# A change to a kernel

A Trainium2 kernel in raw Bass. Each change is traced through the code before it is run; then its result is given, and at the end why.

## The inputs

From the reference program:

~~~python
kernel_name = 'mk_flamingo_gated_d2_seqx_r8_0950f6'
~~~

The reference program's inputs, by name, type and shape:

~~~text
x: float32 [64, 128, 128]
ctx_1024: float32 [64, 77, 128]
mask_BxS2_if1: int32 [64, 77]
g_xattn: float32 [2]
g_ffn: float32 [2]
L0_xattn_W: float32 [128, 128]
L0_xattn_diagonal: float32 [128]
L0_ffn_gate_w: float32 [8, 128]
L0_ffn_wg: float32 [8, 128, 176]
L0_ffn_wu: float32 [8, 128, 176]
L0_ffn_wd: float32 [8, 176, 128]
L0_ffn_swg: float32 [128, 352]
L0_ffn_swu: float32 [128, 352]
L0_ffn_swd: float32 [352, 128]
L1_xattn_qkv_w: float32 [384, 128]
L1_xattn_qkv_b: float32 [384]
L1_xattn_sa_out_w: float32 [128, 128]
L1_xattn_sa_out_b: float32 [128]
L1_xattn_in_proj_w: float32 [384, 128]
L1_xattn_in_proj_b: float32 [384]
L1_xattn_mha_out_w: float32 [128, 128]
L1_xattn_mha_out_b: float32 [128]
L1_xattn_lin1_w: float32 [512, 128]
L1_xattn_lin1_b: float32 [512]
L1_xattn_lin2_w: float32 [128, 512]
L1_xattn_lin2_b: float32 [128]
L1_xattn_ln1_g: float32 [128]
L1_xattn_ln1_b: float32 [128]
L1_xattn_ln2_g: float32 [128]
L1_xattn_ln2_b: float32 [128]
L1_xattn_ln3_g: float32 [128]
L1_xattn_ln3_b: float32 [128]
L1_ffn_w1: float32 [512, 128]
L1_ffn_conv_w: float32 [512, 1, 3]
L1_ffn_conv_b: float32 [512]
L1_ffn_w2: float32 [128, 512]
~~~

## The kernel

This version passes the check below. Parts that the changes do not touch are left out, as marked.

~~~python
import math
from contextlib import ExitStack
import concourse.bass as bass
from concourse import mybir
from concourse.alu_op_type import AluOpType as ALU
ACT = mybir.ActivationFunctionType
AX = mybir.AxisListType
F32 = mybir.dt.float32
F32R = mybir.dt.float32r
BF16 = mybir.dt.bfloat16
I32 = mybir.dt.int32
U32 = mybir.dt.uint32
P = 128
GB = 4
# ... lines 15 to 27 left out
def flamingo_gated(nc, x, ctx_tokens, mask, g_xattn, g_ffn, W, diagonal, gate_w, wg, wu, wd, swg, swu, swd,
# ... lines 29 to 31 left out
    B, S, D = x.shape
# ... lines 33 to 38 left out
    def sem(name):
        s = nc.alloc_semaphore(name=name)
        sems_of_phase.append(s)
        return s
# ... lines 43 to 48 left out
    def bank(stack, name, dt=F32, width=512):
        return stack.enter_context(nc.psum_tensor(name, [P, width], dt))
    with top:
        X = sb(top, "X", [P, B, D])
# ... lines 53 to 65 left out
        E, _, INTER = wg.shape
# ... lines 67 to 73 left out
        TT, TC, RW = 4 * P, 4, D + 1
        CAP = B * S + TT
        TILES = 2 * B * S // TT + E
        QUADS = TILES // 4
        SPARE = E * CAP
        assert TILES == 4 * QUADS and QUADS > 2
        ROUND = 1.5 * 2.0 ** 23
        xs = nc.dram_tensor("routed_rows", [SPARE + TT, RW], F32).ap()
        ys = nc.dram_tensor("routed_out", [TILES * TT, D], F32).ap()
        kd = nc.dram_tensor("context_keys", [NG, P, GB * M], F32).ap()
        vd = nc.dram_tensor("context_values", [NG, M, GB * D], F32).ap()
        homes = sb(top, "homes", [P, 2, B], I32)
# ... lines 86 to 113 left out
        def load_experts_weights(sp):
            sp.dma_start(gwn[:, :], gate_w).then_inc(router_loaded, 16)
            for k, (w, ws) in enumerate(((wg, swg), (wu, swu))):
                sp.dma_start(wsn[:, k, 0:SH], ws).then_inc(up_loaded, 16)
                for at, part in ((k * P, slice(0, P)), (V0 + k * RB, slice(P, INTER))):
# ... lines 119 to 130 left out
        def load_layer1_weights(sp):
            def col(dst, src):
                sp.dma_start(dst, src.rearrange("(c a) -> c a", a=1)).then_inc(layer_loaded, 16)
            def row(i, src):
                sp.dma_start(rows_bc[:, i, :], src.partition_broadcast(P)).then_inc(layer_loaded, 16)
# ... lines 136 to 150 left out
            for i, src in enumerate((sa_out_b, mha_out_b, ln3_b, ln1_g, ln1_b, ln2_g, ln2_b, lin2_b, ln3_g)):
                row(i, src)
# ... lines 153 to 160 left out
        def norm_sems(tag):
            return [sem(f"{tag}_{what}") for what in ("stats", "step", "moments", "eps", "rstd", "normed")]
# ... lines 163 to 167 left out
        def norm_moments(v, g, slot, src, tiles, sems):
            stt, sums, diff, diff2, mean, var, _, _ = (t[:, slot] for t in tiles)
            stats, step, moments, _, _, _ = sems
            for b in range(GB):
                i = v.bn_stats(stt[:, b, :], src(b))
            i.then_inc(stats, 1)
            v.wait_ge(stats, g + 1)
            v.tensor_tensor(diff, stt[:, :, 1], stt[:, :, 4], ALU.subtract)
            v.tensor_tensor(sums, stt[:, :, 1:3], stt[:, :, 4:6], ALU.add).then_inc(step, 1)
# ... lines 177 to 181 left out
            v.scalar_tensor_tensor(out=var, in0=sums[:, :, 1], scalar=1.0 / D, in1=diff2,
                                   op0=ALU.mult, op1=ALU.add).then_inc(moments, 1)
        def norm_apply(v, g, slot, src, dst, tiles, sems):
            mean, rstd_t = tiles[4], tiles[7]
            v.wait_ge(sems[4], g + 1)
            for b in range(GB):
                i = v.tensor_scalar(dst(b), src(b), mean[:, slot, b:b + 1], rstd_t[:, slot, b:b + 1],
                                    ALU.subtract, ALU.mult)
            i.then_inc(sems[5], 1)
        def fold_sems(tag):
            return [sem(f"{tag}_{what}") for what in ("stats", "step", "moments", "eps", "rstd", "shift", "normed")]
        def fold_tiles(stack, tag):
            return norm_tiles(stack, tag) + (sb(stack, f"{tag}_shift", [P, 2, GB]),)
        def fold_moments(v, g, slot, src, tiles, sems):
            stt, sums, diff, diff2, negmean, var = (t[:, slot] for t in tiles[:6])
            stats, step, moments = sems[:3]
            for b in range(GB):
                i = v.bn_stats(stt[:, b, :], src(b))
            i.then_inc(stats, 1)
            v.wait_ge(stats, g + 1)
            v.tensor_tensor(diff, stt[:, :, 1], stt[:, :, 4], ALU.subtract)
            v.tensor_tensor(sums, stt[:, :, 1:3], stt[:, :, 4:6], ALU.add).then_inc(step, 1)
# ... lines 204 to 208 left out
            v.scalar_tensor_tensor(out=var, in0=sums[:, :, 1], scalar=1.0 / D, in1=diff2,
                                   op0=ALU.mult, op1=ALU.add).then_inc(moments, 1)
        def fold_pool(pool, g, slot, tiles, sems):
            negmean, var, vareps, rstd_t, shift_t = (t[:, slot, :] for t in tiles[4:])
            _, _, moments, eps, rstd, shift, normed = sems
            pool.wait_ge(moments, g + 1)
# ... lines 215 to 221 left out
        def fold_apply(act, g, slot, src, dst, tiles, sems):
            rstd_t, shift_t = tiles[7], tiles[8]
            act.wait_ge(sems[5], g + 1)
            for b in range(GB):
                i = act.activation(dst(b), src(b), ACT.Identity, bias=shift_t[:, slot, b:b + 1],
                                   scale=rstd_t[:, slot, b:b + 1])
            i.then_inc(sems[6], 1)
        def lean_sems(tag):
            return [sem(f"{tag}_{what}") for what in ("stats", "pair", "moments", "rstd", "shift", "normed")]
        def lean_tiles(stack, tag):
# ... lines 232 to 241 stand in the diff
            for b in range(GB):
                i = v.bn_aggr(mv[:, b, :], stt[:, b, :])
            i.then_inc(pair, 1)
            v.wait_ge(pair, g + 1)
            if g >= 2:
                v.wait_ge(normed, g - 1)
            v.tensor_scalar(negmean, mv[:, :, 0], -1.0, None, ALU.mult)
            v.tensor_scalar(vareps, mv[:, :, 1], LN_EPS, None, ALU.add).then_inc(moments, 1)
        def lean_pool(pool, g, slot, tiles, sems):
            _, _, vareps, rstd_t, shift_t, negmean = (t[:, slot] for t in tiles)
            _, _, moments, rstd, shift, _ = sems
            pool.wait_ge(moments, g + 1)
# ... lines 254 to 256 left out
        def lean_apply(act, g, slot, src, dst, tiles, sems):
            rstd_t, shift_t = tiles[3], tiles[4]
            act.wait_ge(sems[4], g + 1)
            for b in range(GB):
                i = act.activation(dst(b), src(b), ACT.Identity, bias=shift_t[:, slot, b:b + 1],
                                   scale=rstd_t[:, slot, b:b + 1])
            i.then_inc(sems[5], 1)
        def norm_pool(pool, g, slot, tiles, sems):
            var, vareps, rstd_t = tiles[5], tiles[6], tiles[7]
            _, _, moments, eps, rstd, normed = sems
            pool.wait_ge(moments, g + 1)
# ... lines 268 to 272 left out
        with ExitStack() as st:
# ... lines 274 to 327 left out
            def over_groups(eng, first, second, group, last):
                def prepare(p):
                    first(0, 0, 0)
                    first(1, 0, 1)
# ... lines 332 to 338 left out
                last(NG - 1, 1)
            with nc.Block() as block:
                @block.sync
                def _(sp):
# ... lines 343 to 346 left out
                    def load(g, p, slot):
# ... lines 348 to 352 left out
                        sp.dma_start(X[:, bass.ds(b0, GB), :], x[bass.ds(b0, GB), :, :].rearrange("b s d -> s b d"))\
# ... lines 354 to 399 left out
                def _(pe):
# ... lines 401 to 463 left out
                    def last(g, slot):
                        probsT(g, slot)
                        attend(g, PAIRS - 1, slot)
                    over_groups(pe, transposes, projections, group, last)
                @block.scalar
                def _(act):
# ... lines 470 to 488 left out
                    def first(g, p, slot):
# ... lines 490 to 519 left out
                    over_groups(act, first, relu, group, copy_probsT)
                @block.vector
                def _(v):
                    def x_of(g, b):
                        return X[:, bass.ds(g * GB + b, 1), :].rearrange("p a d -> p (a d)")
                    def moments(g, p, slot):
                        v.wait_ge(x_loaded[slot], 16 * (p + 1))
                        norm_moments(v, g, slot, lambda b: x_of(g, b), ln, lnA)
# ... lines 528 to 531 left out
                    def first(g, p, slot):
                        moments(g, p, slot)
# ... lines 534 to 540 left out
                    def maxima(g, slot):
# ... lines 542 to 549 left out
                        v.tensor_reduce(mx[:, slot, :], sc[:, slot, :, :], AX.X, ALU.max, negate=True)\
# ... lines 551 to 568 left out
                    def group(g, slot, nxt, nxt2, prv, p):
                        if nxt2 is not None:
                            moments(nxt2, p + 1, slot)
# ... lines 572 to 580 left out
                    def last(g, slot):
                        inverse(g, slot)
                        residual(g, slot)
                    over_groups(v, first, scaled_relu, group, last)
        end_phase()
        with ExitStack() as st:
            SLOTS = 3
            rows = [min(P, SH - j * P) for j in range(ST)]
            DOWN_PARTS = [(slice(0, ST - 1), P), (slice(ST - 1, ST), rows[ST - 1])]
# ... lines 590 to 608 left out
            zeros = sb(st, "b_zeros", [P, TC * RW])
# ... lines 610 to 656 left out
            end_i = sb(st, "b_end_i", [P, E], I32)
            xt = xnw[:, :, :, :, :].rearrange("p s c b d -> p (s c) b d")
            wt = sb(st, "b_wt", [P, 4, TC])
            yw = sb(st, "b_yw", [P, 2, TC, D])
# ... lines 661 to 672 left out
            zeros_ready = sem("b_zeros_ready")
            tri_step = sem("b_tri_step")
            tri_ready = sem("b_tri_ready")
            hx_zero = sem("b_hx_zeroed")
            gwT_done = sem("b_gwT_done")
            gwt_ready = sem("b_gwt_ready")
            gwh_ready = sem("b_gwh_ready")
            gwl_ready = sem("b_gwl_ready")
            sup_h = sem("b_shared_up_upper")
            sup_l = sem("b_shared_up_lower")
            sdn_h = sem("b_shared_down_upper")
            sdn_l = sem("b_shared_down_lower")
# ... lines 685 to 690 stand in the diff
            c_done, c_ready = sem("b_ctxT_done"), sem("b_ctxT_ready")
            k_done, k_ready, k_stored = sem("b_keys_done"), sem("b_keys_ready"), sem("b_keys_stored")
            v_done, v_ready, v_stored = sem("b_values_done"), sem("b_values_ready"), sem("b_values_stored")
            normed = lnB[-1]
            xc_ready = sem("b_rows_copied")
            xT_done = sem("b_xT_done")
            xh_ready = sem("b_xh_ready")
            xl_ready = sem("b_xl_ready")
            lg_done = sem("b_logits_done")
# ... lines 700 to 722 left out
            table_ready = sem("b_table_ready")
            padded = sem("b_pads_zeroed")
# ... lines 725 to 753 left out
            DOWN_ORDER = (0, 1, 2)
            def on(g):
                return 0 <= g < NG
            with nc.Block() as block:
                @block.sync
                def _(sp):
# ... lines 760 to 769 left out
                        sp.wait_ge(v_ready, g + 1)
                        sp.dma_start(vd[g, :, :], vs[:, :, :].rearrange("m b d -> m (b d)")).then_inc(v_stored, 16)
                    for i in (1, 2):
                        sp.dma_start(nat[:, 2 + i, :], in_proj_w[i * D:(i + 1) * D, :]).then_inc(kv_loaded, 16)
                    sp.dma_start(cols[:, 2:3], in_proj_b[D:2 * D].rearrange("(c a) -> c a", a=1)).then_inc(kv_loaded, 16)
                    load_context(0)
                    load_context(1)
                    load_layer1_weights(sp)
                    for g in range(NG):
                        store_keys(g)
# ... lines 780 to 785 stand in the diff
                        if later(t, 4):
                            sp.wait_ge(tx_done, t - 3)
                            sp.wait_ge(twt, t - 3)
                        sp.dma_start(xt[:, i, :, :].rearrange("p c d -> p (c d)"),
                                     xs[bass.ds(source_of(t), TT), :].rearrange("(p c) d -> p (c d)", c=TC))\
                          .then_inc(t_loaded[i], 16)
                    def store(t, i):
# ... lines 793 to 806 stand in the diff
                    sp.wait_ge(xT_done, NG)
                    sp.wait_ge(k_stored, 16 * NG)
                    sp.wait_ge(v_stored, 16 * NG)
                    for t in range(3):
                        load(t, 0, t)
                    def body(q):
                        for i in range(4):
                            t = 4 * q + i
                            if exists(t + 3):
                                load(t + 3, q if i == 0 else q + 1, (i + 3) % 4)
# ... lines 817 to 824 left out
                def _(pe):
# ... lines 826 to 834 left out
                    def logits(g):
# ... lines 836 to 842 left out
                        for b in range(GB):
                            cols = slice(b * P, (b + 1) * P)
# ... lines 845 to 857 left out
                    def up(g, j):
                        n, m, s = ST * g + j, rows[j], g % 2
                        cols = slice(j * P, j * P + m)
# ... lines 861 to 873 left out
                    def down(g, j):
                        n, m = ST * g + j, rows[j]
                        first, final = j == DOWN_ORDER[0], j == DOWN_ORDER[-1]
                        pe.wait_ge(hh_ready, n + 1)
                        pe.wait_ge(hl_ready, n + 1)
                        if first:
# ... lines 880 to 883 left out
                        pe.matmul(psY[:, :], dsh[0:m, j, :], hl[0:m, j, :], start=first, stop=False)
# ... lines 885 to 911 left out
                    def values(g):
# ... lines 913 to 915 left out
                        elif g >= 1:
# ... lines 917 to 949 left out
                    def tile_x(t, q, i):
# ... lines 951 to 953 left out
                        for c in range(TC):
# ... lines 955 to 990 left out
                    def tile_yT(t):
# ... lines 992 to 994 left out
                        for c in range(TC):
# ... lines 996 to 1019 left out
                def _(act):
                    def x_of(g, b):
                        return X[:, g * GB + b, :]
# ... lines 1023 to 1065 left out
                    def shared_up_upper():
                        act.wait_ge(up_loaded, 96)
                        for j in range(ST):
                            cols = slice(j * P, j * P + rows[j])
                            act.activation(wsh[:, :, cols], wsn[:, :, cols], ACT.Copy).then_inc(sup_h, 1)
                    def shared_down_upper():
                        act.wait_ge(down_loaded, 80)
                        for tiles, m in DOWN_PARTS:
                            i = act.activation(dsh[0:m, tiles, :], dsn[0:m, tiles, :], ACT.Copy)
# ... lines 1075 to 1183 left out
                def _(pool):
# ... lines 1185 to 1199 left out
                    def fill():
                        pool.memset(zeros[:, :], 0.0).then_inc(zeros_ready, 1)
                        pool.wait_ge(zeros_ready, 1)
                        for i in range(2):
                            k = pool.tensor_copy(hx[:, i, :], zeros[:, 0:GT])
                        k.then_inc(hx_zero, 1)
                    def scatter(g, c):
# ... lines 1207 to 1210 left out
                        for b in range(GB):
                            pool.indirect_dma_start(
                                out=xs, out_offset=bass.IndirectOffsetOnAxis(
                                    ap=slots[:, c, g * GB + b:g * GB + b + 1], axis=0),
# ... lines 1215 to 1242 left out
                    pool.wait_ge(table_ready, 1)
# ... lines 1244 to 1247 left out
                def _(v):
                    def x_of(g, b):
                        return X[:, g * GB + b, :]
                    def moments(g):
                        lean_moments(v, g, g % 2, lambda b: x_of(g, b), ln, lnB)
# ... lines 1253 to 1291 left out
                    def places(g):
# ... lines 1293 to 1302 left out
                        v.tensor_reduce(sf[:, :, g * GB:(g + 1) * GB], pk[:, :, :, :], AX.X, ALU.add).then_inc(bstep, 1)
# ... lines 1304 to 1327 left out
                    def add_y(g):
                        v.wait_ge(yb_done, g + 1)
                        xg = X[:, g * GB:(g + 1) * GB, :].rearrange("p b d -> p (b d)")
                        v.tensor_tensor(xg, psB[:, :], xg, ALU.add).then_inc(x_ready, 1)
                    def expert_lower(e):
                        v.wait_ge(eup_h, e + 1)
                        v.tensor_tensor(wel[:, e, 0:V0 + R1], wel[:, e, 0:V0 + R1].bitcast(F32),
                                        weh[:, e, 0:V0 + R1].bitcast(F32), ALU.subtract)
                        v.tensor_tensor(d0l[:, e, :], d0l[:, e, :].bitcast(F32), d0h[:, e, :].bitcast(F32),
                                        ALU.subtract)
                        v.tensor_tensor(dx1[0:R0, e, :], d1n[0:R0, e, :], dx2[0:R0, e, :].bitcast(F32),
# ... lines 1339 to 1345 stand in the diff
                                        ALU.mult, ALU.add).then_inc(tstep, 1)
                        v.wait_ge(tstep, 2)
                        v.tensor_scalar(cr[:, :], cq[:, :], ROUND, None, ALU.add).then_inc(tstep, 1)
                        v.wait_ge(tstep, 3)
                        v.tensor_scalar(nt[:, :], cr[:, :], ROUND, None, ALU.subtract).then_inc(tstep, 1)
                        v.wait_ge(tstep, 4)
                        v.tensor_tensor(cp[:, :, :], upto[:, :, :], nt[:, :].unsqueeze(1).broadcast_to([P, E, E]),
                                        ALU.mult).then_inc(tstep, 1)
                        v.wait_ge(tstep, 5)
                        v.tensor_reduce(cum[:, :], cp[:, :, :], AX.X, ALU.add).then_inc(tstep, 1)
# ... lines 1356 to 1362 left out
                        v.tensor_reduce(et[:, :], cmp_[:, :, :], AX.X, ALU.add).then_inc(tstep, 1)
                        v.wait_ge(tstep, 8)
                        v.tensor_reduce(stt_[:, :], cmn[:, :, :], AX.X, ALU.add).then_inc(tstep, 1)
                        v.tensor_scalar(exp_i[:, :], et[:, :], E - 1.0, None, ALU.min)
                        v.wait_ge(tstep, 9)
                        v.scalar_tensor_tensor(out=ra[:, :], in0=stt_[:, :], scalar=-float(TT), in1=row_f[:, :],
# ... lines 1369 to 1373 left out
                        v.tensor_scalar(src_i[:, :], rowx[:, :], float(SPARE), None, ALU.min).then_inc(table_ready, 1)
                    def packed_rows():
                        v.tensor_scalar(step_of[:, :], nt[:, 0:E - 1], float(TT), -float(CAP), ALU.mult, ALU.add)
# ... lines 1377 to 1386 left out
                        v.tensor_reduce(moved[:, :, :], overs[:, :, :, :], AX.X, ALU.add).then_inc(hstep, 1)
# ... lines 1388 to 1390 left out
                        v.tensor_copy(homes[:, :, :], movedx[:, :, :])
                    def constants():
                        v.wait_ge(gwT_done, 1)
                        v.tensor_copy(gwt[:, :], psL[:, 0:E]).then_inc(gwt_ready, 1)
                        v.wait_ge(gwh_ready, 1)
                        v.tensor_tensor(gw2[:, E:2 * E], gwt[:, :], gw2[:, 0:E].bitcast(F32), ALU.subtract)\
                         .then_inc(gwl_ready, 1)
                        v.wait_ge(consts_i, 1)
                        v.tensor_copy(iota8[:, :], iota_i[:, :])
                        v.tensor_copy(base8[:, :], base_i[:, :])
                        v.tensor_copy(run[:, 0, :], base_i[:, :])
                        v.tensor_copy(tile_f[:, :], tile_i[:, :])
                        v.tensor_scalar(row_f[:, :], tile_i[:, :], float(TT), None, ALU.mult)
                        v.tensor_scalar(hg[:, 0:1], gates[:, 2:3], 0.5, None, ALU.mult).then_inc(wstep, 1)
                        v.tensor_scalar(hg[:, 1:2], gates[:, 2:3], -0.5, None, ALU.mult).then_inc(wstep, 1)
                        v.memset(kk[:, GB * E:], 0.0).then_inc(consts_f, 1)
                    def shared_up_lower():
                        for j in range(ST):
                            cols = slice(j * P, j * P + rows[j])
# ... lines 1410 to 1412 left out
                    def shared_down_lower():
                        v.wait_ge(sdn_h, 1)
                        for tiles, m in DOWN_PARTS:
                            i = v.tensor_tensor(dsl[0:m, tiles, :], dsn[0:m, tiles, :],
                                                dsh[0:m, tiles, :].bitcast(F32), ALU.subtract)
                        i.then_inc(sdn_l, 1)
                    def group(k):
# ... lines 1420 to 1423 left out
                        if on(k):
                            moments(k)
                        if k == 0:
                            constants()
# ... lines 1428 to 1481 left out
                    def tile_weighted(t, q, i):
# ... lines 1483 to 1486 left out
                        v.tensor_tensor(yw[:, i % 2, :, :], psB[:, :].rearrange("p (c d) -> p c d", c=TC),
                                        wt[:, i, :].unsqueeze(2).broadcast_to([P, TC, D]), ALU.mult)\
# ... lines 1489 to 1531 left out
        step = sem("d_prepare_step")
        ones_ready = sem("d_ones_ready")
        sums_done = sem("d_sums_done")
# ... lines 1535 to 1539 left out
        with ExitStack() as st:
# ... lines 1541 to 1565 left out
            yr = sb(st, "c_yr", [P, 2, 2, GB, D])
# ... lines 1567 to 1601 left out
            lns = [lean_tiles(st, f"c_ln{i}") for i in range(4)]
            psS = st.enter_context(nc.psum_tensor("c_psS", [P, 2, 512], F32))
# ... lines 1604 to 1619 left out
            kbd_loaded = [sem("c_kbd_loaded_even"), sem("c_kbd_loaded_odd")]
            vp_loaded = [sem("c_vp_loaded_even"), sem("c_vp_loaded_odd")]
            sems = [lean_sems(f"c_ln{i}") for i in range(4)]
            n0_ready, n1_ready, n2_ready, n3_ready = (s[-1] for s in sems)
# ... lines 1624 to 1635 left out
            xr_first = sem("c_first_routed_added")
            xr_ready = sem("c_routed_added")
            tp_done, tp_ready = sem("c_probsT_done"), sem("c_probsT_ready")
            pv_done, pvc_ready, ca_ready = sem("c_pv_done"), sem("c_pv_copied"), sem("c_ca_ready")
            out_done, y2_ready = sem("c_out_done"), sem("c_y2_ready")
            t2_done, t2_ready = sem("c_t2_done"), sem("c_t2_ready")
            l1_done = sem("c_lin1_done")
            l1_ready = sem("c_lin1_ready")
            l2_done, y3_ready = sem("c_lin2_done"), sem("c_y3_ready")
            r1_ready, r2_ready = sem("c_r1_ready"), sem("c_r2_ready")
# ... lines 1646 to 1651 stand in the diff
            am = sb(st, "d_am", [P, GB])
            asc = sb(st, "d_asc", [P, GB])
            ais = sb(st, "d_ais", [P, GB])
            xh = sb(st, "d_xh", [P, 2, GB, P + 2], F32R)
            xl = sb(st, "d_xl", [P, 2, GB, P + 2], F32R)
            sl, hz = (kbd[:, i, :, :].rearrange("p b k -> p (b k)")[:, 0:GB * HW].rearrange("p (b k) -> p b k", b=GB)
                      for i in range(2))
            hq, hqT = (vp[:, i, :, :, :, :].rearrange("p b k c d -> p (b k c d)")[:, 0:GB * HW // 2].bitcast(BF16)
                       for i in range(2))
            hq = hq.rearrange("p (b k) -> p b k", b=GB)
# ... lines 1662 to 1702 left out
            def before(step, g, slot, b, lag):
                if b >= lag:
                    step(g, slot, b - lag)
                elif later(g, 1):
                    step(g - 1, 1 - slot, b - lag + GB)
            L1_PLACE = {0: 1, 1: 2, 2: 3, 3: 4}
            def on(g):
                return 0 <= g < NG
            def bcast(t):
                return t[:, :].unsqueeze(1).broadcast_to([P, GB, D])
            with nc.Block() as block:
                @block.sync
                def _(sp):
# ... lines 1716 to 1737 left out
                    def store(g):
                        sp.wait_ge(dx_ready, g + 1)
                        sp.dma_start(out[bass.ds(g * GB, GB), :, :].rearrange("b s d -> s b d"),
                                     X[:, bass.ds(g * GB, GB), :]).then_inc(out_stored, 16)
# ... lines 1742 to 1745 left out
                def _(pe):
# ... lines 1747 to 1767 left out
                    def four(dst, src, idn):
                        for b in range(GB):
                            i = pe.transpose(dst(b), src(b), idn)
# ... lines 1771 to 1773 left out
                    def t0(g):
# ... lines 1775 to 1777 left out
                        elif g >= 1:
# ... lines 1779 to 1794 left out
                    def scores(g, b):
# ... lines 1796 to 1801 left out
                        for k in range(2):
                            half = slice(k * P // 2, (k + 1) * P // 2)
                            i = pe.matmul(psS[:, k, 0:HB], qT[half, slot, b * P:(b + 1) * P],
                                          kbd[half, slot, b, k * HB:(k + 1) * HB], start=True, stop=True)
# ... lines 1806 to 1857 left out
                    def lin1(g, f):
                        if f == 0:
                            pe.wait_ge(t2_ready, g + 1)
                        elif f == 1:
# ... lines 1862 to 1870 left out
                    def lin2(g, half):
                        if half == 0:
# ... lines 1873 to 1875 left out
                        for b in (2 * half, 2 * half + 1):
# ... lines 1877 to 1879 left out
                        if half == 1:
                            i.then_inc(l2_done, 1)
                    def weight_sums():
                        pe.wait_ge(ones_ready, 1)
                        pe.wait_ge(prepv, 1)
                        pe.matmul(psS[:, 0, 0:2], ones[:, :], asum[:, :], start=True, stop=True)\
                          .then_inc(sums_done, 1)
# ... lines 1887 to 1898 left out
                    def group(k):
# ... lines 1900 to 1915 left out
                        if k == 1:
                            weight_sums()
# ... lines 1918 to 2007 left out
                def _(act):
# ... lines 2009 to 2039 left out
                    def apply(i, g, src, dst):
                        lean_apply(act, g, g % 2, src, dst, lns[i], sems[i])
                    def apply0(g):
                        if g >= 1:
                            act.wait_ge(t0_done, g)
                        apply(0, g, lambda b: X[:, g * GB + b, :], lambda b: xn[:, b, :])
# ... lines 2046 to 2175 left out
                    def d_group(g, slot, nxt, nxt2):
                        for b in range(GB):
# ... lines 2178 to 2180 left out
                            elif later(g, 1):
# ... lines 2182 to 2193 left out
                    for k in range(NG + 3):
                        group(k)
                    over_groups(act, d_group, d_tail)
                @block.gpsimd
                def _(pool):
                    def fetch(c, g, half):
                        if g >= 2:
                            pool.wait_ge(xr_ready, g - 1)
                        for b in (2 * half, 2 * half + 1):
# ... lines 2203 to 2209 stand in the diff
                            pool.wait_ge(y2_ready, g - 1)
                        pool.tensor_tensor(r1[:, g % 2, :, :], n1[:, :, :], bcast(rows_bc[:, G1, :]), ALU.mult)\
                            .then_inc(r1_ready, 1)
                    def residual2(g):
                        pool.wait_ge(n2_ready, g + 1)
                        if g >= 1:
                            pool.wait_ge(y3_ready, g)
                        pool.tensor_tensor(r2[:, :, :], n2[:, :, :], bcast(rows_bc[:, G2, :]), ALU.mult)\
                            .then_inc(r2_ready, 1)
                    def last(g):
                        pool.wait_ge(n3_ready, g + 1)
                        if later(g, 1):
                            pool.wait_ge(x_ready, g)
                        pool.tensor_tensor(o3[:, :, :], n3[:, :, :], bcast(g3), ALU.mult).then_inc(o3_ready, 1)
                        pool.wait_ge(o3_ready, g + 1)
                        pool.tensor_tensor(o3[:, :, :], o3[:, :, :], bcast(b3), ALU.add).then_inc(o3b_ready, 1)
# ... lines 2226 to 2233 stand in the diff
                        if on(k):
                            fetch(0, k, 0)
                        if on(k - 1):
                            norm(0, k - 1)
                        if on(k - 5):
                            last(k - 5)
                        if k == 4:
                            pads()
                        if on(k):
                            fetch(1, k, 0)
                        if on(k - 3):
                            norm(2, k - 3)
                        if k == NG + 2:
                            d_norm(1, 1)
                        if on(k):
                            fetch(0, k, 1)
                        if on(k - 1):
                            norm(1, k - 1)
                        if on(k - 3):
# ... lines 2253 to 2258 stand in the diff
                            residual1(k - 1)
                    def constants():
                        pool.memset(pr[:, :, HM:HM + 1], 0.0).then_inc(pads_zeroed, 1)
                        pool.memset(ones[:, :], 1.0)
                        pool.memset(ones_bf[:, :], 1.0)
                        pool.memset(big[:, :], BIG).then_inc(ones_ready, 1)
                    def pads():
                        pool.memset(xh[:, :, :, :].bitcast(F32), 0.0)
                        pool.memset(xl[:, :, :, :].bitcast(F32), 0.0).then_inc(d_padded, 1)
                    def d_norm(g, slot):
# ... lines 2269 to 2275 left out
                        for b in range(GB):
                            i = pool.tensor_scalar(dxn[:, b, :], X[:, g * GB + b, :], negmean[:, b:b + 1],
                                                   rstd_t[:, b:b + 1], ALU.add, ALU.mult)
                        i.then_inc(dnormed, 1)
                    def d_group(g, slot, nxt, nxt2):
                        if nxt2 is not None:
                            d_norm(nxt2, slot)
                        if later(g, 1) is False:
                            last(NG - 1)
                    for k in range(NG + 4):
                        group(k)
                    over_groups(pool, d_group, lambda: None)
                @block.vector
                def _(v):
                    def x_of(g, b):
                        return X[:, bass.ds(g * GB + b, 1), :].rearrange("p a d -> p (a d)")
# ... lines 2292 to 2305 stand in the diff
                        v.tensor_scalar(bvb[:, i, :], ident[:, :], 0.0, cols[:, c:c + 1], ALU.mult, ALU.add)\
                         .then_inc(rowsum_step, 1)
                    v.wait_ge(rowsum_step, 2)
                    v.sem_inc(bvb_ready, 1)
                    v.tensor_tensor(r1b0, rows_bc[:, B1, :], rows_bc[:, MHO, :], ALU.add).then_inc(rowsum_step, 1)
                    v.tensor_tensor(rb[:, 1, :], rows_bc[:, B2, :], rows_bc[:, L2B, :], ALU.add).then_inc(rowsum_step, 1)
                    v.tensor_scalar(g3[:, :], rows_bc[:, 8, :], gates[:, 1:2], None, ALU.mult)
                    v.tensor_scalar(b3[:, :], rows_bc[:, 2, :], gates[:, 1:2], None, ALU.mult)
                    v.wait_ge(wT_ready, 5)
                    v.tensor_scalar(qg[:, :], tr[:, 2, :], cols[:, 4:5], None, ALU.mult)
# ... lines 2316 to 2328 left out
                    v.sem_inc(consts_ready, 1)
# ... lines 2330 to 2356 left out
                    def moments1(g):
                        v.wait_ge(y1_ready, g + 1)
                        moments(1, g, lambda b: y1[:, b, :])
                    def biggest(g, b):
                        s4 = psS[:, :, 0:HB].rearrange("p k (h m) -> p k h m", m=M)
                        v.wait_ge(s_done, GB * g + b + 1)
                        v.tensor_reduce(mx[:, b % 2, :].rearrange("p (k h) -> p k h", k=2), s4, AX.X, ALU.max)\
# ... lines 2364 to 2372 left out
                    def sums(g, b):
# ... lines 2374 to 2377 left out
                        v.tensor_reduce(sm[:, b % 2, :], pr[:, b % 2, 0:HM].rearrange("p (h m) -> p h m", h=H), AX.X,
# ... lines 2379 to 2399 left out
                    def moments2(g):
                        v.wait_ge(y2_ready, g + 1)
                        moments(2, g, lambda b: y2[:, b, :])
# ... lines 2403 to 2409 left out
                    def moments3(g):
                        v.wait_ge(y3_ready, g + 1)
                        moments(3, g, lambda b: y3[:, b, :])
                    def add_x(g):
                        v.wait_ge(o3b_ready, g + 1)
                        xg = X[:, bass.ds(g * GB, GB), :].rearrange("p b d -> p (b d)")
                        v.tensor_tensor(xg, xg, o3[:, :, :].rearrange("p b d -> p (b d)"), ALU.add).then_inc(x_ready, 1)
                    def weight_sums():
                        v.wait_ge(ffn_loaded, 64)
                        for i, w in enumerate((w1n, w2n)):
# ... lines 2420 to 2432 stand in the diff
                                                  rmean[:, i:i + 1], BIG, ALU.mult, ALU.add)
                        ins.then_inc(step, 1)
                        v.wait_ge(step, 3)
                        v.tensor_scalar(ta[:, :, :], ta[:, :, :], BIG, 1.0, ALU.subtract, ALU.min).then_inc(step, 1)
                        v.wait_ge(step, 4)
                        v.tensor_scalar(ta[:, :, :], ta[:, :, :], -1.0, None, ALU.max).then_inc(step, 1)
                        v.wait_ge(step, 5)
                    def tap_weights():
                        for k in range(TAPS):
# ... lines 2442 to 2459 left out
                    def lower_weights():
                        for k in range(TAPS):
                            v.wait_ge(wkh_ready, k + 1)
                            v.tensor_tensor(wkl[:, k, :], psPrep[k], wkh[:, k, :].bitcast(F32), ALU.subtract)\
                             .then_inc(wkl_ready, 1)
                    def group(k):
                        if on(k - 2):
                            biggest(k - 2, 0)
                            below_biggest(k - 2, 0)
# ... lines 2469 to 2477 stand in the diff
                            d_moments(1, 1)
                        if on(k - 2):
                            biggest(k - 2, 1)
                        if on(k - 3):
                            normalise(k - 3)
                        if k == NG + 2:
                            x_max(0)
                            token_scale(0)
                        if on(k - 2):
                            below_biggest(k - 2, 1)
# ... lines 2488 to 2491 left out
                        if k == NG + 2:
                            quantise(0)
                        if on(k - 2):
                            inverses(k - 2, 0)
                            biggest(k - 2, 2)
                            below_biggest(k - 2, 2)
                        if on(k - 4):
                            third_sum(k - 4)
                        if on(k - 1):
# ... lines 2501 to 2506 stand in the diff
                        if on(k - 2):
                            sums(k - 2, 1)
                        if on(k - 4):
                            moments3(k - 4)
                        if k == NG + 2:
                            lower_weights()
                        if on(k - 2):
                            inverses(k - 2, 1)
                            biggest(k - 2, 3)
                            sums(k - 2, 2)
                            below_biggest(k - 2, 3)
                            inverses(k - 2, 2)
                        if on(k - 5):
                            add_x(k - 5)
# ... lines 2521 to 2527 stand in the diff
                    def d_moments(g, slot):
                        lean_moments(v, g, slot, lambda b: d_x_of(g, b), dln, lnD)
                    def x_max(g):
                        v.wait_ge(dnormed, g + 1)
                        v.tensor_reduce(am[:, :], dxn[:, :, :], AX.X, ALU.max, apply_absolute_value=True)\
                         .then_inc(am_ready, 1)
                    def token_scale(g):
                        v.wait_ge(am_ready, g + 1)
                        v.tensor_scalar(ais[:, :], am[:, :], 1e-5, 1.0 / QMAX, ALU.max, ALU.mult).then_inc(ais_ready, 1)
# ... lines 2537 to 2553 left out
                    def hidden_scale(g, b, slot):
                        n = GB * g + b
                        v.wait_ge(sl_ready, n + 1)
                        v.tensor_reduce(hm[:, b:b + 1], sl[:, b, :], AX.X, ALU.max, apply_absolute_value=True)\
# ... lines 2558 to 2583 left out
                    def d_group(g, slot, nxt, nxt2):
                        for b in range(GB):
                            if b >= 1:
                                hidden_round(g, b - 1)
                            elif later(g, 1):
# ... lines 2589 to 2598 left out
                            if b == 1 and later(g, 1):
                                hidden_factor(g - 1, 1 - slot)
                            if b == 2 and later(g, 1):
                                final(g - 1, 1 - slot)
                            if b == 3 and nxt2 is not None:
                                x_max(nxt2)
                            if later(g, 1) is False and b == 3:
                                add_x(NG - 1)
                                v.wait_ge(x_ready, NG)
                    def d_tail():
# ... lines 2609 to 2614 stand in the diff
                    x_max(1)
                    token_scale(1)
                    quantise(1)
                    third_sum(NG - 1)
                    moments3(NG - 1)
                    add_x(NG - 2)
                    over_groups(v, d_group, d_tail)
_INS = ['x', 'ctx_1024', 'mask_BxS2_if1', 'g_xattn', 'g_ffn', 'L0_xattn_W', 'L0_xattn_diagonal',
        'L0_ffn_gate_w', 'L0_ffn_wg', 'L0_ffn_wu', 'L0_ffn_wd', 'L0_ffn_swg', 'L0_ffn_swu', 'L0_ffn_swd',
        'L1_xattn_qkv_w', 'L1_xattn_qkv_b', 'L1_xattn_sa_out_w', 'L1_xattn_sa_out_b',
# ... lines 2625 to 2642 left out
~~~

## The check

Each version is built for the chip and then run in the instruction-level simulator with its race detector on. The run must end, and the outputs must be finite and agree with the reference within bounds. A version can fail by a data race, a semaphore race, a deadlock, NaN or inf, wrong values, a read of memory that it has not written, or a refusal by the build. The simulator fills memory that was never written with NaN and refuses most reads of bytes that still belong to an earlier tile.

## Change 1, to the kernel above

~~~diff
--- before.py
+++ after.py
@@ -232,10 +232,10 @@
             return (sb(stack, f"{tag}_stats", [P, 2, GB, 6]), sb(stack, f"{tag}_mv", [P, 2, GB, 2]),
                     sb(stack, f"{tag}_vareps", [P, 2, GB]), sb(stack, f"{tag}_rstd", [P, 2, GB]),
                     sb(stack, f"{tag}_shift", [P, 2, GB]), sb(stack, f"{tag}_negmean", [P, 2, GB]))
-        def lean_moments(v, g, slot, src, tiles, sems):
+        def lean_moments(v, g, slot, src, tiles, sems, first=0):
             stt, mv, vareps, _, _, negmean = (t[:, slot] for t in tiles)
             stats, pair, moments, _, _, normed = sems
-            for b in range(GB):
+            for b in range(first, GB):
                 i = v.bn_stats(stt[:, b, :], src(b))
             i.then_inc(stats, 1)
             v.wait_ge(stats, g + 1)
@@ -685,6 +685,7 @@
             eup_h = sem("b_expert_upper")
             eup_l = sem("b_expert_lower")
             lnB = lean_sems("b_ln")
+            end_ready = sem("b_ends_ready")
             kv_loaded = sem("b_key_weights_loaded")
             wkvT_done, wkvT_ready = sem("b_key_weights_T_done"), sem("b_key_weights_T_ready")
             ctx_loaded = [sem("b_ctx_loaded_even"), sem("b_ctx_loaded_odd")]
@@ -780,6 +781,10 @@
                         store_values(g)
                         if g + 2 < NG:
                             load_context(g + 2)
+                        if g == 3:
+                            sp.wait_ge(zeros_ready, 1)
+                            sp.dma_start(xs[SPARE:SPARE + TT, :].rearrange("(p c) d -> p (c d)", c=TC), zeros[:, :])\
+                              .then_inc(padded, 16)
                     def source_of(t):
                         return sp.value_load(src_i[0:1, bass.ds(t, 1)], min_val=0, max_val=SPARE)
                     def load(t, q, i):
@@ -793,14 +798,12 @@
                         sp.wait_ge(tyw, t + 1)
                         sp.dma_start(ys[bass.ds(t * TT, TT), :].rearrange("(p c) d -> p (c d)", c=TC),
                                      yw[:, i % 2, :, :].rearrange("p c d -> p (c d)")).then_inc(t_stored[i % 2], 16)
-                    sp.wait_ge(zeros_ready, 1)
-                    sp.wait_ge(table_ready, 1)
+                    sp.wait_ge(end_ready, 1)
                     for e in range(E):
                         end = sp.value_load(end_i[0:1, e:e + 1], min_val=0, max_val=SPARE - TT)
                         sp.dma_start(xs[bass.ds(end, TT), :].rearrange("(p c) d -> p (c d)", c=TC), zeros[:, :])\
                           .then_inc(padded, 16)
-                    sp.dma_start(xs[SPARE:SPARE + TT, :].rearrange("(p c) d -> p (c d)", c=TC), zeros[:, :])\
-                      .then_inc(padded, 16)
+                    sp.wait_ge(table_ready, 1)
                     sp.wait_ge(padded, 16 * (E + 1))
                     for s in range(SLOTS):
                         sp.wait_ge(scattered[s], 16 * 2 * GB * len(range(s, NG, SLOTS)))
@@ -1339,7 +1342,7 @@
                                         ALU.subtract).then_inc(eup_l, 1)
                     def table():
                         last = run[:, NG % 2, :]
-                        v.tensor_copy(end_i[:, :], last)
+                        v.tensor_copy(end_i[:, :], last).then_inc(end_ready, 1)
                         v.tensor_tensor(cnt[:, :], last, base8[:, :], ALU.subtract).then_inc(tstep, 1)
                         v.wait_ge(tstep, 1)
                         v.tensor_scalar(cq[:, :], cnt[:, :], 1.0 / TT, (TT - 1.0) / TT - 0.5 + 0.5 / TT,
@@ -1646,6 +1649,8 @@
             o3_ready, o3b_ready = sem("c_o3_product"), sem("c_o3_ready")
             x_ready = sem("c_x_ready")
             got = [sem("c_routed_even"), sem("c_routed_odd")]
+            got_first = sem("c_routed_first_half")
+            first_step = sem("c_first_half_added")
             TQ_LAG = 2
             O_LAG = 3
             dxn, za, zb, xq = (yr[:, i // 2, i % 2, :, :] for i in range(4))
@@ -2203,7 +2208,8 @@
                             pool.indirect_dma_start(
                                 out=yr[:, g % 2, c, b, :], out_offset=None, in_=ys,
                                 in_offset=bass.IndirectOffsetOnAxis(
-                                    ap=homes[:, c, g * GB + b:g * GB + b + 1], axis=0)).then_inc(got[g % 2], 16)
+                                    ap=homes[:, c, g * GB + b:g * GB + b + 1], axis=0))\
+                                .then_inc(got_first if g == 0 and half == 0 else got[g % 2], 16)
                     def residual1(g):
                         pool.wait_ge(n1_ready, g + 1)
                         if g >= 2:
@@ -2226,8 +2232,6 @@
                     def norm(i, g):
                         lean_pool(pool, g, g % 2, lns[i], sems[i])
                     def group(k):
-                        if k == 0:
-                            constants()
                         if k == NG + 2:
                             pool.wait_ge(xr_ready, NG)
                             d_norm(0, 0)
@@ -2253,6 +2257,8 @@
                             residual2(k - 3)
                         if on(k):
                             fetch(1, k, 1)
+                        if k == 0:
+                            constants()
                         if on(k - 4):
                             norm(3, k - 4)
                         if on(k - 1):
@@ -2292,14 +2298,32 @@
                     def moments(i, g, src):
                         lean_moments(v, g, g % 2, src, lns[i], sems[i])
                     def add_routed(g):
-                        v.wait_ge(got[g % 2], 16 * 2 * GB * (g // 2 + 1))
+                        v.wait_ge(got[g % 2], 16 * 2 * GB * (g // 2 + 1) - (0 if g % 2 else 16 * GB))
                         xg = X[:, g * GB:(g + 1) * GB, :]
                         v.tensor_tensor(xg, xg, yr[:, g % 2, 0, :, :], ALU.add).then_inc(xr_first, 1)
                         v.wait_ge(xr_first, g + 1)
                         v.tensor_tensor(xg, xg, yr[:, g % 2, 1, :, :], ALU.add).then_inc(xr_ready, 1)
+                    def add_first():
+                        stt = lns[0][0][:, 0]
+                        for half in range(2):
+                            v.wait_ge(got[0] if half else got_first, 16 * GB)
+                            bs = slice(2 * half, 2 * half + 2)
+                            v.tensor_tensor(X[:, bs, :], X[:, bs, :], yr[:, 0, 0, bs, :], ALU.add)\
+                             .then_inc(first_step, 1)
+                            v.wait_ge(first_step, 2 * half + 1)
+                            i = v.tensor_tensor(X[:, bs, :], X[:, bs, :], yr[:, 0, 1, bs, :], ALU.add)
+                            if half == 0:
+                                i.then_inc(first_step, 1)
+                                v.wait_ge(first_step, 2)
+                                for b in range(2):
+                                    v.bn_stats(stt[:, b, :], X[:, b, :])
+                            else:
+                                i.then_inc(xr_ready, 1)
+                        v.sem_inc(xr_first, 1)
                     def moments0(g):
                         v.wait_ge(xr_ready, g + 1)
-                        moments(0, g, lambda b: X[:, g * GB + b, :])
+                        lean_moments(v, g, g % 2, lambda b: X[:, g * GB + b, :], lns[0], sems[0],
+                                     first=2 if g == 0 else 0)
                     v.memset(kbd[:, 0, :, :], 0.0).then_inc(kbd_zeroed, 1)
                     v.wait_ge(layer_loaded, ALL_LOADED)
                     for i, c in enumerate((0, 3)):
@@ -2420,13 +2444,14 @@
                             ins = v.tensor_reduce(asum[:, i:i + 1], w[:, :, :].rearrange("p c d -> p (c d)"), AX.X,
                                                   ALU.add, apply_absolute_value=True)
                         ins.then_inc(prepv, 1)
-                    def ternary_weights():
+                    def ternary_scale():
                         v.wait_ge(sums_done, 1)
                         v.tensor_scalar(mean[:, :], psS[:, 0, 0:2], 1.0 / W_COUNT, 1e-5, ALU.mult, ALU.max)\
                           .then_inc(step, 1)
                         v.wait_ge(step, 1)
                         v.reciprocal(rmean[:, :], mean[:, :])
                         v.tensor_scalar(sw2[:, :], mean[:, 1:2], gates[:, 3:4], None, ALU.mult).then_inc(step, 1)
+                    def ternary_weights():
                         v.wait_ge(step, 2)
                         for i, w in enumerate((w1n, w2n)):
                             ins = v.tensor_scalar(ta[:, i, :], w[:, :, :].rearrange("p c d -> p (c d)"),
@@ -2469,9 +2494,8 @@
                         if on(k - 1):
                             moments0(k - 1)
                         if k == 1:
-                            weight_sums()
                             row_parts()
-                            ternary_weights()
+                            ternary_scale()
                         if k == NG + 2:
                             v.wait_ge(x_ready, NG - 3)
                             d_moments(0, 0)
@@ -2501,6 +2525,7 @@
                             first_sum(k - 1)
                             moments1(k - 1)
                         if k == 1:
+                            ternary_weights()
                             tap_weights()
                         if k == 2:
                             bias_parts()
@@ -2521,7 +2546,9 @@
                         if on(k - 2):
                             sums(k - 2, 3)
                             inverses(k - 2, 3)
-                        if on(k):
+                        if k == 0:
+                            add_first()
+                        elif on(k):
                             add_routed(k)
                     def d_x_of(g, b):
                         return X[:, bass.ds(g * GB + b, 1), :].rearrange("p a d -> p (a d)")
@@ -2609,6 +2636,7 @@
                         hidden_round(NG - 1, GB - 1)
                         hidden_factor(NG - 1, 1)
                         final(NG - 1, 1)
+                    weight_sums()
                     for k in range(NG + 3):
                         group(k)
                     x_lower(0, 0)
~~~

### Trace

1. The hunks, in order:
   - `lean_moments` gains `first=0`. The `bn_stats` loop runs `range(first, GB)`.
   - New phase-b semaphore `end_ready`.
   - SP, in its group loop at `g == 3`: waits `zeros_ready` and writes zeros to `xs[SPARE:SPARE+TT]`, adding 16 to `padded`.
   - SP, after the loop: waits `end_ready` before the E end-row DMAs. The `table_ready` wait moves after them, and the late spare DMA is gone.
   - `table()`: the copy to `end_i` increments `end_ready`.
   - New `got_first` and `first_step`.
   - `fetch`: group 0, half 0 increments `got_first` instead of `got[0]`.
   - Pool: `constants()` moves behind the four group-0 fetches.
   - Vector: `add_routed` threshold changed for even g; new `add_first`; `moments0` passes `first=2` for g=0.
   - Vector: `ternary_weights` is split into `ternary_scale` and the rest. The rest runs after `moments1`. `weight_sums()` runs before the group loop.

2. `padded`. Does the total still come out? Spare DMA 16, end DMAs 16·E, wait `16 * (E + 1)`. That equals the full sum, and there is no smaller wait on it in the printed lines. All are DMAs on one semaphore in flight together, but only the full total is waited for, which is the value the Trainium skill (DMA: Bandwidth & Descriptors) says proves that data landed. The count needs the loop to reach g=3, so NG ≥ 4. NG's definition is left out. The phase-c code waits `x_ready, NG - 3` at `k == NG + 2`, which suits only NG above 3. Closed on that evidence.

3. Does the early spare write meet anything? The source `zeros` is written by `pool.memset(...).then_inc(zeros_ready, 1)`, and SP waits for 1. The later end DMAs stand behind that same wait on SP, so removing the second `zeros_ready` wait is sound. Later readers of spare rows come after `padded`. The concurrent writers of `xs` are the scatters, whose slots lie inside the experts' regions below `SPARE = E * CAP`, since a token goes to an expert at most once and CAP = B·S+TT. The spare rows begin at SPARE, so they are disjoint. Could the SP wait hang? `fill` has no wait before its memset; its call site is left out. No cycle shows.

4. End rows. `end_i` is written by `v.tensor_copy(end_i[:, :], last).then_inc(end_ready, 1)`, and the increment is on the producing instruction. SP value-loads `end_i` after it. The rows written are [end, end+TT), starting at the final count of expert e. Scatters still in flight write rows below that end. At worst end = e·CAP + B·S, so end+TT = (e+1)·CAP, not past the next region. `src_i` is first loaded in `load`, still after `table_ready`. Closed.

5. Fetch counts, with GB = 4.
   - Group 0, half 0: c=0 and c=1, two DMAs each, so 4·16 = 64 on `got_first`.
   - Half 1: 64 on `got[0]`.
   - Group 1: 8·16 = 128 on `got[1]`; the wait is 128 − 0.
   - Group 2: `got[0]` reaches 64+128 = 192; the wait is 16·8·2 − 64 = 192.
   - Group 4: 320; the wait is 384 − 64 = 320.
   
   All agree.

6. Can group 2's increments satisfy `got[0] >= 64` in `add_first`? `fetch(c, 2, half)` begins with `pool.wait_ge(xr_ready, 1)`. `xr_ready` gets its first increment from the last add in `add_first`, after that wait. So only half 1's four DMAs can meet it.

7. `add_first` on `first_step`. Half 0, c=0 add gives 1; wait 2·0+1 = 1. The c=1 add gives 2; wait 2; then `bn_stats` of X blocks 0 and 1. Half 1, c=0 add gives 3; wait 2·1+1 = 3; the c=1 add increments `xr_ready`. Each same-engine read of just-written X is behind a semaphore, as the Trainium skill (VectorE) demands. Slot 0 of `yr` is refetched for g=2 only after `xr_ready` 1. The half-0 adds were waited for and the half-1 c=0 add reached 3, so no read of slot 0 is outstanding. Shapes are [P,2,D] on all operands.

8. `v.sem_inc(xr_first, 1)` is sequencer-only and may fire before the last add completes. Does something rely on it? The printed waiter is `add_routed`: g=1 waits for 2, needing this increment and its own first add. Since `sem_inc` is in front in the same program, the wait for 2 still requires the add. g=2 waits for 3. Completion of `add_first` is announced by `xr_ready`, which is attached to the add itself. Closed.

9. Statistics for group 0. `stt = lns[0][0][:, 0]` is the stats tile, slot 0; `add_first` fills b=0,1. `moments0(0)` waits `xr_ready` 1, runs b=2,3, increments `stats` to 1, waits `g + 1 = 1`, then `bn_aggr` reads b=0..3. Are b=0,1 finished? They are earlier on the Vector queue, strict FIFO by the Trainium skill, with several semaphore-waited instructions after them. X blocks 2,3 are complete by `xr_ready`. For g ≥ 1, `first=0` fills all four. The other callers use the default. No unwritten stats are read.

10. Pool `constants` after the fetches. Group-0 fetches have no semaphore wait (`g >= 2` only), so `ones_ready` and `pads_zeroed` are still signalled without dependence on Vector. PE's printed `weight_sums` waits `ones_ready` and is at k=1. `pads_zeroed` keeps its increment; its waiters are left out, but a waiter only waits longer.

11. Early `weight_sums`. It waits `ffn_loaded` 64 in front of group(0). Could that load depend on Vector's group 0? The SP lines are left out; setup in front already signals `kbd_zeroed` and `bvb_ready`, and no printed line gates the weight load on group work. `prepv` still gets its first increment here, ahead of `row_parts`. PE's matmul waits `prepv` 1 and reads `asum`.

12. The split. `ternary_scale` waits `sums_done`, reads `psS[:, 0, 0:2]`, and moves `step` to 1 then 2. Its place relative to `row_parts`, `moments0` and `tap_weights` is unchanged, so any semaphore raised later on Vector still covers the PSUM read before PE's `scores(0, …)`. `ternary_weights` opens with `v.wait_ge(step, 2)`, then 3, 4, 5, and `tap_weights` follows directly. `ta` is written later but read at the old place, so its lifetime shrinks. `rmean` was issued before the `sw2` instruction carrying step 2.

13. Could the delay deadlock? Between the halves Vector waits `y1_ready` 1 in `moments1(0)`. `tap_weights` already stood after that call, so the consumers of taps cannot be upstream of y1. Only a waiter on `step` 3 to 5 would matter, and every printed wait on it is on Vector.

14. Weighing. No printed line yields a fault. The riskiest new access is the `bn_aggr` read of blocks 0,1 written in `add_first`, closed by the `stats` wait behind b=3. The riskiest count is `got[0]` at 64, closed by `pool.wait_ge(xr_ready, g - 1)`. What remains is unseen: the order of the `ffn_loaded` DMAs, the call of `fill`, and NG. The forecast is a pass.

Verdict before the run: it passes the check (chance of passing: 86 in 100).

### Result

The version passed the check. It also gave the right result on a Trainium2 chip.

## Why change 1 passed

A near version failed with a data race:

~~~text
PsumBankConflict: PSUM bank conflict (core 0): PE WRITE(c_psS) and the earlier DVE READ(c_psS) both use PSUM bank 0, partitions 0-31, and nothing orders them: the earlier instruction is DVE instruction #1330 and engine PE is only synchronized with DVE instructions through #1329.
[cut]
~~~

From that version to this one:

~~~diff
--- before.py
+++ after.py
@@ -2445,5 +2445,5 @@
                                                   ALU.add, apply_absolute_value=True)
                         ins.then_inc(prepv, 1)
-                    def ternary_weights():
+                    def ternary_scale():
                         v.wait_ge(sums_done, 1)
                         v.tensor_scalar(mean[:, :], psS[:, 0, 0:2], 1.0 / W_COUNT, 1e-5, ALU.mult, ALU.max)\
@@ -2452,4 +2452,5 @@
                         v.reciprocal(rmean[:, :], mean[:, :])
                         v.tensor_scalar(sw2[:, :], mean[:, 1:2], gates[:, 3:4], None, ALU.mult).then_inc(step, 1)
+                    def ternary_weights():
                         v.wait_ge(step, 2)
                         for i, w in enumerate((w1n, w2n)):
@@ -2495,4 +2496,5 @@
                         if k == 1:
                             row_parts()
+                            ternary_scale()
                         if k == NG + 2:
                             v.wait_ge(x_ready, NG - 3)
~~~

The fragile place is the Vector read of `psS[:, 0, 0:2]` in `ternary_scale`. PE later writes `psS[:, k, 0:HB]` in `scores`, and for k=0 that is the same bank.

In the near version, all of `ternary_weights`, this read included, ran after `moments1(k - 1)`. The message says PE was synchronised with DVE only through #1329 while the read was #1330. Likely #1329 is the `vareps` instruction that carries `.then_inc(moments, 1)` at the end of `moments1(0)`. That increment starts the Pool and ScalarE chain towards PE's next `scores`, and the read came right behind it.

Here `ternary_scale()` stands after `row_parts()` and before `moments1(0)`. The read increments `step`, and `v.wait_ge(step, 1)` holds Vector until it has finished, so the later `moments` increment covers it. Only the part that touches `w1n`, `w2n`, `rmean` and `ta` moved behind `moments1`, and it reads no PSUM.

The message gives the deciding rule: accesses by two engines to one PSUM bank and the same partitions must be ordered. The Trainium skill (PSUM) says the same per bank and quadrant. PE's own waits before `scores` are left out, so the exact chain is likely, not shown.

The trace in hindsight. The forecast was right. Step 12 decided it: the `psS` read keeps its old place, ahead of what PE waits for. It did not name `v.wait_ge(step, 1)` or the increment at the end of `moments1(0)`, and step 14 ranked the `bn_aggr` read and the `got[0]` count as riskier. 

The counts of steps 5 to 7 recompute: 64, 128, 192 and 320 on `got`, and 1, 2, 3 on `first_step`. Step 2 inferred NG ≥ 4 from `NG - 3`, a guess. Steps 3, 11 and 12 leaned on left-out lines: the call of `fill`, the load behind `ffn_loaded`, and PE's waits. The pass settles these for the simulator, and the separate chip run gave the right result.

To carry over. When a block that reads a shared PSUM bank is moved later on its engine, find the last increment through which the bank's next writer is synchronised with that engine, and keep the read before it (completed, where that increment is sequencer-only), or make the writer wait for an increment that covers the read. The part that does not touch that bank may go behind, if nothing that waits for that increment relies on the part's other accesses or on its increments.
